# A change to a kernel

A Trainium2 kernel in raw Bass. Each change is traced through the code before it is run; then its result is given, and at the end why.

## The inputs

From the reference program:

~~~python
kernel_name = 'mk_xattn_ffn_d1_seqx_r8_b5b2c8'
~~~

The reference program's inputs, by name, type and shape:

~~~text
x: float32 [8, 128, 512]
ctx_4096: float32 [8, 128, 512]
pos_BxS2: int32 [8, 128]
mask_BxSxS2_ik0: int32 [8, 128, 128]
L0_xattn_Wq: float32 [512, 4096]
L0_xattn_Wk: float32 [512, 1024]
L0_xattn_Wv: float32 [512, 1024]
L0_xattn_Wo: float32 [4096, 512]
L0_ffn_router_weight: float32 [64, 512]
L0_ffn_router_bias: float32 [64]
L0_ffn_expert_bias: float32 [64, 512]
~~~

## The kernel

This version passes the check below. Parts that the changes do not touch are left out, as marked.

~~~python
from contextlib import ExitStack
import numpy as np
import concourse.bass as bass
from concourse import mybir
F32 = mybir.dt.float32
F32R = mybir.dt.float32r
BF16 = mybir.dt.bfloat16
I32 = mybir.dt.int32
ALU = mybir.AluOpType
ACT = mybir.ActivationFunctionType
X_AXIS = mybir.AxisListType.X
B, S, E = 8, 128, 512
KV, GH, D = 8, 4, 128
NX, TOP = 64, 8
MAX_POS, THETA = 512, 10000.0
EPS = 1e-5
SCALE = float(D) ** -0.5
MASKED = -(2.0**100)
P = 128
W = 512
C = E // P
T = B * S
HALF = D // 2
HB = W // S
NH = T // W
KB = KV // GH
STEPS = KV * B
QT = KV * NH * GH
AHEAD = 7
FIRST = 2
U_K = 0
U_V = U_K + KV * NH
U_Q = U_V + KB * B
X_AFTER = 5
KEYS = [(0, 0), (1, 0), (0, 1), (1, 1)] + [(g, half) for g in range(2, KV) for half in range(NH)]
RA, RB = 2, 4
A_Q = KV
B_O = KB * C
FF = 4
WK = 4
def xattn_ffn(nc, x, ctx, pos, mask, rope, wq, wk, wv, wo, router, router_bias, expert_bias, out):
    with ExitStack() as stack:
        kib = 1024
        base = -(-nc.sbuf_base // 32) * 32
        def at(name, cols, dt, offset, parts=P):
            return nc.alloc_sbuf_tensor_at(name, [parts] + cols, dt, offset=base + int(offset * kib))
        def bank(name):
            return stack.enter_context(nc.psum_tensor(name, [P, W], F32))
        def sem(name):
            return stack.enter_context(nc.semaphore(name))
        xT_hi = at("xT_hi", [C, T], F32R, 0)
        xT_lo = at("xT_lo", [C, T], F32R, 16)
        resid = at("resid", [B, E], F32, 32)
# ... lines 54 to 58 left out
        table = at("table", [B, 2 * D], F32, 90)
        mask_in = at("mask_in", [B, S], I32, 98)
        ctx_in = at("ctx_in", [C, T], F32, 74)
        ff_x = at("ff_x", [FF, E], F32, 58)
        ff_xT = at("ff_xT", [E], F32, 66)
        ff_out = at("ff_out", [2, E], F32, 68)
        ff_exp = at("ff_exp", [NX], F32, 72)
        ff_prob = at("ff_prob", [NX], F32, 72.25)
        ff_rest = at("ff_rest", [NX], F32, 72.5)
        ff_kept = at("ff_kept", [NX], F32, 72.75)
        ff_keptT = at("ff_keptT", [S], F32, 73, NX)
        wv_hi = [at("wv0_hi", [C, W], F32R, 122), at("wv1_hi", [C, W], F32R, 138)]
        wv_lo = [at("wv0_lo", [C, W], F32R, 130), at("wv1_lo", [C, W], F32R, 146)]
        wq_hi = at("wq_hi", [GH, C, D], F32R, 122)
# ... lines 73 to 90 left out
        x_norm = at("x_norm", [2, E], F32, 198)
        ident = at("ident", [P], F32, 202)
        routerT = at("routerT", [C, NX], F32, 202.5)
        ebias = at("ebias", [E], F32, 203.5, NX)
        ones = at("ones", [P], F32, 206.75, 1)
        rbias = at("rbias", [NX], F32, 205.5, 1)
        pos_in = at("pos_in", [B], I32, 205.75)
        pos_wrap = at("pos_wrap", [B], F32, 205.8125)
        pos_sum = at("pos_sum", [B], F32, 205.875)
# ... lines 100 to 104 left out
        power = at("power", [B], F32, 206.3125)
# ... lines 106 to 108 left out
        ff_stats = at("ff_stats", [6], F32, 206.4375)
        ff_mv = at("ff_mv", [2], F32, 206.46875)
        ff_var = at("ff_var", [1], F32, 206.5)
        ff_rstd = at("ff_rstd", [1], F32, 206.53125)
        ff_negmax = at("ff_negmax", [1], F32, 206.5625)
        ff_sum = at("ff_sum", [1], F32, 206.59375)
        ff_rsum = at("ff_rsum", [1], F32, 206.625)
        ff_top = at("ff_top", [TOP], F32, 206.65625)
        ff_wsum = at("ff_wsum", [2], F32, 206.6875)
        warm = at("warm", [1], F32, 206.71875)
        assert base + int(207.25 * kib) <= nc.sbuf_usable_end
        proj = [bank("proj0"), bank("proj1")]
        score = [bank("score0"), bank("score1")]
        probT = bank("probT")
        attnT = bank("attnT")
        outp = [bank("outp0"), bank("outp1")]
        key_banks = proj + outp
        table_bank = [score[0], score[1], probT, attnT]
        mixes = [[(proj[1], slice(0, E))]] * (B - 2) + [[(score[1], slice(0, E))],
                                                        [(score[0], slice(0, E // 2)), (probT, slice(E // 2, E))]]
        x_bank = [probT, attnT]
        dma_a = [sem(f"dma_a{i}") for i in range(RA)]
        dma_b = [sem(f"dma_b{i}") for i in range(RB)]
# ... lines 132 to 140 left out
        ones_done = sem("ones_done")
# ... lines 142 to 159 left out
        proj_free = sem("proj_free")
# ... lines 161 to 175 left out
        pt_lo = sem("pt_lo")
# ... lines 177 to 182 left out
        acc_done = sem("acc_done")
        f_stats = sem("f_stats")
        f_mv = sem("f_mv")
        f_var = sem("f_var")
        f_rstd = sem("f_rstd")
        f_x = sem("f_x")
        f_xT = sem("f_xT")
        f_xTs = sem("f_xTs")
        f_logit = sem("f_logit")
        f_max = sem("f_max")
        f_exp = sem("f_exp")
        f_rsum = sem("f_rsum")
        f_prob = sem("f_prob")
        f_top = sem("f_top")
        f_rest = sem("f_rest")
        f_kept = sem("f_kept")
        f_wsum = sem("f_wsum")
        f_keptT = sem("f_keptT")
        f_keptTs = sem("f_keptTs")
        f_mix = sem("f_mix")
        f_scaled = sem("f_scaled")
        f_added = sem("f_added")
        f_out = sem("f_out")
        def projection_bank(u):
            return key_banks[u % len(key_banks)] if u < U_V else proj[u % 2]
        block = stack.enter_context(nc.Block())
        def wait_ring(eng, sems, r, ring):
            r0, g, per = r if isinstance(r, tuple) else (r, 0, 0)
            eng.wait_ge(sems[r0 % ring], 16 * (r0 // ring + 1) + g * (16 * per // ring))
        def heads(tile):
            return tile.rearrange("p (h k) -> p h k", h=GH)
        def chunks(tile):
            return tile.rearrange("p (c k) -> p c k", c=C)
        @block.sync
        def _(sp):
            def load_wo(g, h):
                sp.wait_ge(b_lo, B_O - RB + h + 1 + g * GH)
                sp.dma_start(ring_b[:, h, :], wo[bass.ds(g * (GH * D) + h * D, D), :]).then_inc(dma_b[h % RB], 16)
            def load_wq(g, h):
                sp.wait_ge(a_lo, A_Q - RA + h + 1 + g * GH)
                sp.dma_start(ring_a[:, h % RA, :], wq[bass.ds(g * (GH * P) + h * P, P), :]).then_inc(dma_a[h % RA], 16)
            def load_wv(i):
                half, c = i // C, i % C
                sp.dma_start(ring_b[:, i % RB, :], wv[c * P:(c + 1) * P, half * W:(half + 1) * W]).then_inc(dma_b[i % RB], 16)
            for half in range(NH):
                sp.dma_start(ring_a[:, half, :], wk[half]).then_inc(dma_a[half], 16)
                for c in range(C):
                    cols = slice(half * W, (half + 1) * W)
                    sp.dma_start(ctx_in[:, c, cols], ctx[c * P:(c + 1) * P, cols]).then_inc(dma_ctx[half * C + c], 16)
            for r in range(RA, KV):
                sp.wait_ge(a_lo, r - RA + 1)
                sp.dma_start(ring_a[:, r % RA, :], wk[r]).then_inc(dma_a[r % RA], 16)
                if r == RA + 1:
                    sp.wait_ge(dma_table[B - 1], 16)
                    for half in range(NH):
                        rows = slice(half * HB, (half + 1) * HB)
                        sp.dma_start(resid[:, rows, :], x[rows].rearrange("b s e -> s b e")).then_inc(dma_x[half], 16)
                if r == RA + 2:
                    sp.dma_start(mask_in[:, :, :], mask).then_inc(dma_mask, 16)
                    sp.dma_start(routerT[:, :, :], router).then_inc(dma_router, 16)
                    sp.dma_start(ebias[:, :], expert_bias).then_inc(dma_ffn, 16)
                    sp.dma_start(rbias[:, :], router_bias.unsqueeze(0)).then_inc(dma_ffn, 16)
                if r == RA + 3:
                    for i in range(RB):
                        load_wv(i)
            for i in range(RB, KB * C):
                sp.wait_ge(b_lo, i - RB + 1)
                load_wv(i)
            load_wq(0, 0)
            load_wq(0, 1)
            for h in range(GH):
                load_wo(0, h)
            load_wq(0, 2)
            load_wq(0, 3)
            load_wq(1, 0)
            load_wq(1, 1)
            def stream(g):
                for h in range(GH):
                    load_wo(g + 1, h)
                load_wq(g + 1, 2)
                load_wq(g + 1, 3)
            with sp.Fori(0, KV - 2) as g:
                stream(g)
                load_wq(g + 2, 0)
                load_wq(g + 2, 1)
            stream(KV - 2)
            for b in range(B):
                for i, (_, cols) in enumerate(mixes[b]):
                    sp.wait_ge(f_out, b + i + 1)
                    sp.dma_start(out[b, :, cols], ff_out[:, b % 2, cols]).then_inc(dma_out[b % 2], 16)
            for i, stored in enumerate(dma_out):
                sp.wait_ge(stored, 16 * sum(len(mixes[b]) for b in range(i, B, 2)))
        @block.gpsimd
        def _(pool):
            def rotate(k, half):
                k0, g, per = k
                pool.wait_ge(rot_done, k0 + 1 + g * per)
                pool.tensor_tensor(rot[:, k0 % 2, :], rot[:, k0 % 2, :], sinT[:, half * W:(half + 1) * W],
                                   ALU.mult).then_inc(sin_done, 1)
            def lo_a(dst, hi, slot, count):
                pool.wait_ge(a_hi, count)
                pool.tensor_tensor(dst, chunks(ring_a[:, slot, :]), hi.bitcast(F32), ALU.subtract).then_inc(a_lo, 1)
            def lo_b(dst, hi, slot, count):
                pool.wait_ge(b_hi, count)
                pool.tensor_tensor(dst, ring_b[:, slot, :], hi.bitcast(F32), ALU.subtract).then_inc(b_lo, 1)
            pool.memset(ident[:, :], 0.0).then_inc(ident_done, 1)
            pool.memset(power[:, :], -0.5).then_inc(power_done, 1)
            pool.memset(ones[:, :], 1.0).then_inc(ones_done, 1)
            pool.wait_ge(ident_done, 1)
            pool.affine_select(out=ident[:, :], in_=ident[:, :], compare_op=ALU.not_equal, fill=1.0, base=0,
                               pattern=[[-1, P]], channel_multiplier=1).then_inc(ident_done, 1)
            pool.wait_ge(pos_done, 1)
            for b in range(B):
                pool.indirect_dma_start(table[:, b, :], None, rope,
# ... lines 297 to 315 left out
            def soften(p, count):
                pool.wait_ge(rsum_done, count)
                pool.tensor_tensor(probs[:, p], probs[:, p], rsum[:, p, :].unsqueeze(2).broadcast_to([P, GH, S]),
                                   ALU.mult).then_inc(soft_done, 1)
            def lo_v(g, b, first):
                n = b + g * B
                pool.wait_ge(vhi_done, n + 1)
                if not (first and b < 2):
                    pool.wait_ge(pv_done, n - 1)
                pool.tensor_tensor(v_lo[:, b % 2, :], values[:, b, bass.ds(g * D, D)], v_hi[:, b % 2, :].bitcast(F32),
                                   ALU.subtract).then_inc(vlo_done, 1)
            for j in range(AHEAD):
                rotate((KV * NH + j, 0, 0), j // GH % NH)
# ... lines 329 to 334 left out
            def step(g, b, first=False, last=False):
                n = b + g * B
                if not (first and b < 2):
                    lo_v(g, b, first)
                if not (first and b == 0) and not (last and b + AHEAD - 1 >= B):
                    rotate((KV * NH + AHEAD - 1 + b, g, B), (b + AHEAD - 1) // GH % NH)
                if b < GH and not last:
                    lo_a(wq_lo[:, b], wq_hi[:, b], b % RA, A_Q + GH + b + 1 + g * GH)
                if b == 0 and not first:
                    for h in range(GH):
                        lo_b(wo_lo[:, h, :], wo_hi[:, h, :], h, KB * C + h + 1 + g * GH)
                if last:
                    ffn(b)
                if first and b == 0:
                    lo_v(0, 1, True)
                if not (last and b + FIRST >= B):
                    soften(b % 2, n + FIRST + 1)
            def ffn(b):
                if b >= 3:
                    ffn_add(b - 3)
                if 1 <= b < B + 1:
                    ffn_rstd(b - 1)
            def ffn_rstd(b):
                pool.wait_ge(f_var, b + 1)
                if b >= 1:
                    pool.wait_ge(f_x, b)
                pool.tensor_tensor(ff_rstd[:, :], ff_var[:, :], power[:, 0:1], ALU.pow).then_inc(f_rstd, 1)
            def ffn_add(b):
                pool.wait_ge(f_scaled, b + 1)
                pool.tensor_tensor(resid[:, b, :], ff_x[:, b % FF, :], resid[:, b, :], ALU.add).then_inc(f_added, 1)
            for b in range(B):
                step(0, b, first=True)
            with pool.Fori(1, KV - 1) as g:
# ... lines 368 to 374 left out
        def _(act):
            def swap_halves(u, k):
# ... lines 377 to 381 left out
                act.activation(rot[0:HALF, k0 % 2, :], bank[HALF:P, :], ACT.Copy)
                act.activation(rot[HALF:P, k0 % 2, :], bank[0:HALF, :], ACT.Copy).then_inc(rot_done, 1)
            def hi_a(dst, slot):
                act.activation(dst, chunks(ring_a[:, slot, :]), ACT.Copy).then_inc(a_hi, 1)
            def hi_b(dst, slot):
                act.activation(dst, ring_b[:, slot, :], ACT.Copy).then_inc(b_hi, 1)
            def hi_x(b):
                act.wait_ge(x_ps, b + 1)
                act.activation(xT_hi[:, :, b * S:(b + 1) * S], chunks(x_bank[b % 2][:, :]), ACT.Copy).then_inc(x_hi, 1)
# ... lines 391 to 393 left out
            def copy_table(half):
                for kind, dst in enumerate((cosT, sinT)):
                    i = 2 * half + kind
                    act.wait_ge(table_ps, i + 1)
                    act.activation(dst[:, half * W:(half + 1) * W], table_bank[i][:, :], ACT.Copy).then_inc(table_done, 1)
# ... lines 399 to 435 left out
            def hi_v(g, b, first):
                if not (first and b < 2):
                    act.wait_ge(pv_done, b + g * B - 1)
                act.activation(v_hi[:, b % 2, :], values[:, b, bass.ds(g * D, D)], ACT.Copy).then_inc(vhi_done, 1)
# ... lines 440 to 444 left out
            def hi_wo(g, h):
                wait_ring(act, dma_b, (B_O + h, g, GH), RB)
                hi_b(wo_hi[:, h, :], h)
# ... lines 448 to 457 left out
            def step(g, b, first=False, last=False):
                n = b + g * B
                if not (first and b == 0):
                    if not (last and b + AHEAD - 1 >= B):
                        swap_halves((U_Q + AHEAD - 1 + b, g, B), KV * NH + AHEAD - 1 + b)
                    if not (first and b == 1):
                        hi_v(g, b, first)
                        hi_p(n, False)
                if b < GH and not last:
                    wait_ring(act, dma_a, (A_Q + GH + b, g, GH), RA)
                    act.wait_ge(proj_done, U_Q + GH + b + 1 + g * B)
                    hi_a(wq_hi[:, b], b % RA)
                if b == 0 and not first:
                    for h in range(GH):
                        act.wait_ge(o_done, n * GH - GH + h + 1)
                        hi_wo(g, h)
                if last:
                    ffn(b, 0)
                if not (last and b + FIRST >= B) and not (first and b == 0):
                    exps(b % 2, n + FIRST + 1)
                act.wait_ge(pv_done, n + 1)
                if not (first and b == 0):
                    act.wait_ge(o_done, n * GH)
                act.activation(oT_hi[:, :], attnT[:, :], ACT.Copy).then_inc(ot_hi, 1)
                if first and b == 0:
                    hi_v(0, 1, True)
                    hi_p(1, False)
                    exps(0, FIRST + 1)
                if last:
                    ffn(b, 1)
            def ffn(b, part):
                if part == 0 and b >= 3:
                    ffn_scale(b - 3)
                if part == 0 and b >= 2:
                    ffn_xT(b - 2)
                if part == 0 and b >= 3:
                    ffn_kept(b - 3)
                if part == 1 and b >= 2:
                    ffn_exp(b - 2)
            def ffn_xT(b):
                act.wait_ge(f_xT, b + 1)
                if b >= 1:
                    act.wait_ge(f_logit, b)
                act.activation(ff_xT[:, :], proj[0][:, :], ACT.Copy).then_inc(f_xTs, 1)
            def ffn_scale(b):
                act.wait_ge(f_wsum, b + 1)
                act.activation(ff_x[:, b % FF, :], ff_x[:, b % FF, :], ACT.Copy,
                               scale=ff_wsum[:, b % 2:b % 2 + 1]).then_inc(f_scaled, 1)
            def ffn_exp(b):
                act.wait_ge(f_max, b + 1)
                if b >= 1:
                    act.wait_ge(f_prob, b)
                act.activation(ff_exp[:, :], proj[0][:, 0:NX], ACT.Exp, bias=ff_negmax[:, :],
                               accum_out=ff_sum[:, :]).then_inc(f_exp, 1)
            def ffn_kept(b):
                act.wait_ge(f_keptT, b + 1)
                if b >= 1:
                    act.wait_ge(f_mix, b)
                act.activation(ff_keptT[:, :], mixes[b][0][0][0:NX, 0:S], ACT.Copy).then_inc(f_keptTs, 1)
            for b in range(B):
                step(0, b, first=True)
            with act.Fori(1, KV - 1) as g:
# ... lines 520 to 526 left out
            ffn_kept(B - 2)
            ffn_scale(B - 2)
            ffn_exp(B - 1)
            ffn_scale(B - 1)
            ffn_kept(B - 1)
        @block.vector
        def _(dve):
            def times_cos(u, k, g, per, dst, half):
                dve.wait_ge(rot_done, k + 1 + g * per)
                dve.tensor_tensor(dst, projection_bank(u)[:, :], cosT[:, half * W:(half + 1) * W],
                                  ALU.mult).then_inc(proj_free, 1)
            def add_rotated(u, k, g, per, dst):
                dve.wait_ge(sin_done, k + 1 + g * per)
                dve.wait_ge(proj_free, u + 1 + g * per)
                dve.tensor_tensor(dst, dst, rot[:, k % 2, :], ALU.add).then_inc(rope_done, 1)
            dve.wait_ge(dma_pos, 16)
            dve.tensor_scalar(pos_wrap[:, :], pos_in[:, :], 0.0, float(MAX_POS), ALU.is_lt, ALU.mult).then_inc(pos_wrapped, 1)
            dve.wait_ge(pos_wrapped, 1)
            dve.tensor_tensor(pos_sum[:, :], pos_in[:, :], pos_wrap[:, :], ALU.add).then_inc(pos_summed, 1)
            dve.wait_ge(pos_summed, 1)
            dve.tensor_scalar(pos_idx[:, :], pos_sum[:, :], 0.0, float(MAX_POS - 1), ALU.max, ALU.min).then_inc(pos_done, 1)
            for half in range(NH):
                dve.wait_ge(a_hi, half + 1)
                dve.tensor_tensor(wk_lo[:, half], chunks(ring_a[:, half, :]), wk_hi[:, half].bitcast(F32), ALU.subtract).then_inc(a_lo, 1)
                for c in range(C):
                    cols = slice(half * W, (half + 1) * W)
                    dve.wait_ge(ctx_hi, half * C + c + 1)
                    dve.tensor_tensor(ctxT_lo[:, c, cols], ctx_in[:, c, cols], ctxT_hi[:, c, cols].bitcast(F32),
                                      ALU.subtract).then_inc(ctx_lo, 1)
            for k, (g, half) in enumerate(KEYS):
                dst = kT[:, g, half * W:(half + 1) * W]
# ... lines 558 to 569 left out
            def copy_values(i):
                half, b = i // B, i % B
                dve.wait_ge(proj_done, U_V + i + 1)
                dve.tensor_copy(values[:, b, half * W:(half + 1) * W], proj[i % 2][:, :]).then_inc(proj_free, 1)
# ... lines 574 to 630 left out
            def accumulate(b, count, first):
                dve.wait_ge(o_done, count * GH)
                if not first:
                    dve.wait_ge(acc_done, count - B)
                dve.tensor_tensor(resid[:, b, :], resid[:, b, :], outp[b % 2][:, :], ALU.add).then_inc(acc_done, 1)
# ... lines 636 to 654 left out
            def step(g, b, first=False, last=False):
                n = b + g * B
                ahead = not (last and b + FIRST >= B)
                if ahead:
                    mask_scores(b % 2, (b + FIRST) % B, n + FIRST + 1)
                query = not (last and b + AHEAD - 1 >= B)
                if query:
                    if not (first and b + AHEAD - 1 < 2 * GH):
                        dve.wait_ge(qk_done, ((b + AHEAD - 1) // GH - 1) * GH + g * B)
                    rope_query(b + AHEAD - 1, g, 0)
                if last:
                    ffn(b, 0)
                if not (first and b == 1):
                    lo_p(n)
                if ahead:
                    row_max(b % 2, n + FIRST + 1)
                if query:
                    rope_query(b + AHEAD - 1, g, 1)
                accumulate((b - 1) % B, n, first)
                if last:
                    ffn(b, 1)
                if ahead:
                    invert_sums(b % 2, n + FIRST + 1)
                lo_o(n)
                if last:
                    ffn(b, 2)
            def ffn(b, part):
                if part == 0 and b >= 3:
                    ffn_keep(b - 3)
                if part == 1 and b >= 1:
                    ffn_stats(b - 1)
                if part == 2 and b >= 2:
                    ffn_max(b - 2)
                if part == 2 and b >= 1:
                    ffn_norm(b - 1)
                if part == 2 and b >= 3:
                    ffn_out(b - 3)
            def ffn_stats(b):
                dve.wait_ge(acc_done, B * (KV - 1) + b + 1)
                dve.bn_stats(ff_stats[:, :], resid[:, b, :]).then_inc(f_stats, 1)
                dve.wait_ge(f_stats, b + 1)
                if b >= 1:
                    dve.wait_ge(f_x, b)
                dve.bn_aggr(ff_mv[:, :], ff_stats[:, :]).then_inc(f_mv, 1)
                dve.wait_ge(f_mv, b + 1)
                if b >= 1:
                    dve.wait_ge(f_rstd, b)
                dve.tensor_scalar(ff_var[:, :], ff_mv[:, 1:2], EPS, None, ALU.add).then_inc(f_var, 1)
            def ffn_norm(b):
                dve.wait_ge(f_rstd, b + 1)
                if b >= FF:
                    dve.wait_ge(f_xT, b - FF + 1)
                    dve.wait_ge(f_added, b - FF + 1)
                dve.tensor_scalar(ff_x[:, b % FF, :], resid[:, b, :], ff_mv[:, 0:1], ff_rstd[:, :],
                                  ALU.subtract, ALU.mult).then_inc(f_x, 1)
            def ffn_max(b):
                dve.wait_ge(f_logit, b + 1)
                if b >= 1:
                    dve.wait_ge(f_exp, b)
                dve.tensor_reduce(ff_negmax[:, :], proj[0][:, 0:NX], X_AXIS, ALU.max, negate=True).then_inc(f_max, 1)
            def ffn_keep(b):
                dve.wait_ge(f_exp, b + 1)
                dve.reciprocal(ff_rsum[:, :], ff_sum[:, :]).then_inc(f_rsum, 1)
                dve.wait_ge(f_rsum, b + 1)
                dve.tensor_scalar(ff_prob[:, :], ff_exp[:, :], ff_rsum[:, :], None, ALU.mult).then_inc(f_prob, 1)
                dve.wait_ge(f_prob, b + 1)
                dve.max(ff_top[:, :], ff_prob[:, :]).then_inc(f_top, 1)
                dve.wait_ge(f_top, b + 1)
                dve.match_replace(ff_rest[:, :], ff_top[:, :], ff_prob[:, :], 0.0).then_inc(f_rest, 1)
                if b >= 2:
                    dve.wait_ge(f_scaled, b - 1)
                dve.tensor_reduce(ff_wsum[:, b % 2:b % 2 + 1], ff_top[:, :], X_AXIS, ALU.add).then_inc(f_wsum, 1)
                dve.wait_ge(f_rest, b + 1)
                if b >= 1:
                    dve.wait_ge(f_keptT, b)
                dve.tensor_tensor(ff_kept[:, :], ff_prob[:, :], ff_rest[:, :], ALU.subtract).then_inc(f_kept, 1)
            def ffn_out(b):
                dve.wait_ge(f_added, b + 1)
                if b >= 2:
                    dve.wait_ge(dma_out[b % 2], 16 * (b // 2))
                for i, (bank, cols) in enumerate(mixes[b]):
                    dve.wait_ge(f_mix, b + i + 1)
                    dve.tensor_tensor(ff_out[:, b % 2, cols], resid[:, b, cols], bank[:, cols], ALU.add).then_inc(f_out, 1)
            for b in range(1, B):
                step(0, b, first=True)
            with dve.Fori(1, KV - 1) as g:
# ... lines 741 to 745 left out
            accumulate(B - 1, STEPS, False)
            ffn(B, 1)
            ffn_max(B - 2)
            ffn_norm(B - 1)
            ffn_keep(B - 2)
            ffn_out(B - 3)
            ffn_max(B - 1)
# ... lines 753 to 756 left out
        def _(pe):
# ... lines 758 to 762 left out
            def three(ps, pairs):
                for i, operands in enumerate(pairs):
                    last = pair(ps, operands, i == 0, i == len(pairs) - 1)
                return last
# ... lines 767 to 811 left out
            def project_query(b0, g):
                h, half = b0 % GH, b0 // GH % NH
                if half == 0:
                    pe.wait_ge(a_lo, A_Q + b0 // B * GH + h + 1 + g * GH)
                pe.wait_ge(proj_free, U_Q + b0 - 1 + g * B)
                cols = slice(half * W, (half + 1) * W)
                three(proj[b0 % 2][:, :], [(wq_hi[:, h, c, :], wq_lo[:, h, c, :],
                                            xT_hi[:, c, cols], xT_lo[:, c, cols]) for c in range(C)]).then_inc(proj_done, 1)
# ... lines 820 to 829 left out
            def step(g, b, first=False, last=False):
                n = b + g * B
                if not (last and b + FIRST >= B):
                    scores(b + FIRST, g)
                pe.wait_ge(soft_done, n + 1)
                if not (first and b == 0):
                    pe.wait_ge(pt_lo, n)
                for h in range(GH):
                    ins = pe.transpose(probT[:, h * S:(h + 1) * S], probs[:, b % 2, h, :], ident[:, :])
                ins.then_inc(pt_done, 1)
                if not (first and b == 0):
                    output((b - 1) % B, n - 1, first and b < 3, b == 1, g, (lambda: ffn(b, 0)) if last else None)
                if first and b == 0:
                    project_query(AHEAD, 0)
                pe.wait_ge(pt_lo, n + 1)
                pe.wait_ge(vlo_done, n + 1)
                if not (first and b == 0):
                    pe.wait_ge(ot_lo, n)
                three(attnT[:, :], [(v_hi[:, b % 2, :], v_lo[:, b % 2, :], pT_hi[:, :], pT_lo[:, :])]).then_inc(pv_done, 1)
                if not (last and b + AHEAD >= B) and not (first and b == 0):
                    project_query(b + AHEAD, g)
                if last:
                    ffn(b, 1)
            def output(b, n, first, fresh, g, before_last=None):
                pe.wait_ge(ot_lo, n + 1)
                if not first:
                    pe.wait_ge(acc_done, n - 1)
                for h in range(GH):
                    if fresh:
                        pe.wait_ge(b_lo, KB * C + h + 1 + g * GH)
                    cols = slice(h * S, (h + 1) * S)
                    w = (wo_hi[:, h, :], wo_lo[:, h, :])
                    if before_last and h == GH - 1:
                        before_last()
                    pe.matmul(outp[b % 2][:, :], oT_hi[:, cols], w[0], start=h == 0, stop=False)
                    pe.matmul(outp[b % 2][:, :], oT_hi[:, cols], w[1], start=False, stop=False)
                    pe.matmul(outp[b % 2][:, :], oT_lo[:, cols], w[0], start=False, stop=h == GH - 1).then_inc(o_done, 1)
            def ffn(b, part):
                if part == 0 and b >= 2:
                    ffn_xT(b - 2)
                if part == 0 and b >= 3:
                    ffn_kept(b - 3)
                if part == 1 and b >= 2:
                    ffn_logits(b - 2)
                if part == 1 and b >= 3:
                    ffn_mix(b - 3)
            def ffn_xT(b):
                pe.wait_ge(f_x, b + 1)
                if b == 0:
                    pe.wait_ge(proj_free, U_Q + QT - 1)
                else:
                    pe.wait_ge(f_exp, b)
                for c in range(C):
                    last = pe.transpose(proj[0][:, c * P:(c + 1) * P], ff_x[:, b % FF, c * P:(c + 1) * P], ident[:, :])
                last.then_inc(f_xT, 1)
            def ffn_logits(b):
                pe.wait_ge(f_xTs, b + 1)
                if b == 0:
                    pe.wait_ge(dma_router, 16)
                    pe.wait_ge(ones_done, 1)
                    pe.wait_ge(dma_ffn, 32)
                for c in range(C):
                    pe.matmul(proj[0][:, 0:NX], ff_xT[:, c * P:(c + 1) * P], routerT[:, c, :], start=c == 0, stop=False)
                pe.matmul(proj[0][:, 0:NX], ones[:, :], rbias[:, :], start=False, stop=True).then_inc(f_logit, 1)
            def ffn_kept(b):
                pe.wait_ge(f_kept, b + 1)
                if b == 0:
                    pe.wait_ge(proj_free, U_Q + QT)
                elif b < B - 2:
                    pe.wait_ge(f_out, b)
                else:
                    pe.wait_ge(exp_done, STEPS)
                    pe.wait_ge(pt_lo, STEPS)
                pe.transpose(mixes[b][0][0][0:NX, 0:S], ff_kept[:, :], ident[:, :]).then_inc(f_keptT, 1)
            def ffn_mix(b):
                pe.wait_ge(f_keptTs, b + 1)
                for bank, cols in mixes[b]:
                    pe.matmul(bank[:, cols], ff_keptT[:, :], ebias[:, cols], start=True, stop=True).then_inc(f_mix, 1)
            for j in range(AHEAD):
                if j % GH == 0:
                    pe.wait_ge(x_lo, (j // GH + 1) * HB)
# ... lines 911 to 930 left out
def rope_table():
    inv = (np.float32(1.0) / np.float32(THETA) ** (np.arange(0, D, 2, dtype=np.float32) / np.float32(D))).astype(np.float32)
    angle = np.arange(MAX_POS, dtype=np.float32)[:, None] * inv[None, :]
    cos, sin = np.cos(angle), np.sin(angle)
    return np.concatenate([cos, cos, -sin, sin], axis=1).astype(np.float32)
def kernel(x, ctx_4096, pos_BxS2, mask_BxSxS2_ik0, L0_xattn_Wq, L0_xattn_Wk, L0_xattn_Wv, L0_xattn_Wo,
# ... lines 937 to 939 left out
    def tiled(w, n):
        return w.reshape(C, P, n, D).transpose(2, 1, 0, 3).reshape(n, P, C * D)
# ... lines 942 to 957 left out
    ins = [nc.dram_tensor(k, a.shape, mybir.dt.from_np(a.dtype), kind="ExternalInput").ap() for k, a in arrays.items()]
    out = nc.dram_tensor("out", (B, S, E), F32, kind="ExternalOutput").ap()
# ... lines 960 to 962 left out
~~~

## The check

Each version is built for the chip and then run in the instruction-level simulator with its race detector on. The run must end, and the outputs must be finite and agree with the reference within bounds. A version can fail by a data race, a semaphore race, a deadlock, NaN or inf, wrong values, a read of memory that it has not written, or a refusal by the build. The simulator fills memory that was never written with NaN and refuses most reads of bytes that still belong to an earlier tile.

## Change 1, to the kernel above

~~~diff
--- before.py
+++ after.py
@@ -36,7 +36,7 @@
 RA, RB = 2, 4
 A_Q = KV
 B_O = KB * C
-FF = 4
+FF = 2
 WK = 4
 def xattn_ffn(nc, x, ctx, pos, mask, rope, wq, wk, wv, wo, router, router_bias, expert_bias, out):
     with ExitStack() as stack:
@@ -59,14 +59,19 @@
         table = at("table", [B, 2 * D], F32, 90)
         mask_in = at("mask_in", [B, S], I32, 98)
         ctx_in = at("ctx_in", [C, T], F32, 74)
-        ff_x = at("ff_x", [FF, E], F32, 58)
+        ff_y = at("ff_y", [FF, E], F32, 58)
+        ff_eb_hi = at("ff_eb_hi", [E], F32R, 62)
+        ff_eb_lo = at("ff_eb_lo", [E], F32R, 64)
         ff_xT = at("ff_xT", [E], F32, 66)
         ff_out = at("ff_out", [2, E], F32, 68)
-        ff_exp = at("ff_exp", [NX], F32, 72)
-        ff_prob = at("ff_prob", [NX], F32, 72.25)
-        ff_rest = at("ff_rest", [NX], F32, 72.5)
-        ff_kept = at("ff_kept", [NX], F32, 72.75)
-        ff_keptT = at("ff_keptT", [S], F32, 73, NX)
+        ff_logit = at("ff_logit", [NX], F32, 72)
+        ff_exp = at("ff_exp", [FF, NX], F32, 72.25)
+        ff_rest = at("ff_rest", [FF, NX], F32, 72.75)
+        ff_kept = at("ff_kept", [NX], F32, 73.25)
+        ff_split = at("ff_split", [2, NX], F32R, 73.5)
+        ff_splitT = at("ff_splitT", [S], F32R, 74)
+        ff_colsum = at("ff_colsum", [NX], F32, 74.5)
+        ff_shift = at("ff_shift", [2, NX], F32, 74.75)
         wv_hi = [at("wv0_hi", [C, W], F32R, 122), at("wv1_hi", [C, W], F32R, 138)]
         wv_lo = [at("wv0_lo", [C, W], F32R, 130), at("wv1_lo", [C, W], F32R, 146)]
         wq_hi = at("wq_hi", [GH, C, D], F32R, 122)
@@ -91,9 +96,9 @@
         x_norm = at("x_norm", [2, E], F32, 198)
         ident = at("ident", [P], F32, 202)
         routerT = at("routerT", [C, NX], F32, 202.5)
-        ebias = at("ebias", [E], F32, 203.5, NX)
-        ones = at("ones", [P], F32, 206.75, 1)
-        rbias = at("rbias", [NX], F32, 205.5, 1)
+        ebias = at("ebias", [E], F32, 203.5)
+        ones = at("ones", [P], F32, 206.75)
+        rbias = at("rbias", [NX], F32, 205.5)
         pos_in = at("pos_in", [B], I32, 205.75)
         pos_wrap = at("pos_wrap", [B], F32, 205.8125)
         pos_sum = at("pos_sum", [B], F32, 205.875)
@@ -109,12 +114,16 @@
         ff_stats = at("ff_stats", [6], F32, 206.4375)
         ff_mv = at("ff_mv", [2], F32, 206.46875)
         ff_var = at("ff_var", [1], F32, 206.5)
-        ff_rstd = at("ff_rstd", [1], F32, 206.53125)
-        ff_negmax = at("ff_negmax", [1], F32, 206.5625)
-        ff_sum = at("ff_sum", [1], F32, 206.59375)
-        ff_rsum = at("ff_rsum", [1], F32, 206.625)
+        ff_rstd = at("ff_rstd", [2], F32, 206.53125)
+        ff_mr = at("ff_mr", [2], F32, 206.5625)
+        ff_negmax = at("ff_negmax", [1], F32, 206.59375)
+        ff_sum = at("ff_sum", [FF], F32, 206.625)
         ff_top = at("ff_top", [TOP], F32, 206.65625)
-        ff_wsum = at("ff_wsum", [2], F32, 206.6875)
+        ff_kept_sum = at("ff_kept_sum", [1], F32, 206.6875)
+        ff_rsum = at("ff_rsum", [FF], F32, 75.25)
+        ff_weight = at("ff_weight", [1], F32, 75.28125)
+        ff_scale = at("ff_scale", [2], F32, 75.3125)
+        ff_bias = at("ff_bias", [2], F32, 75.34375)
         warm = at("warm", [1], F32, 206.71875)
         assert base + int(207.25 * kib) <= nc.sbuf_usable_end
         proj = [bank("proj0"), bank("proj1")]
@@ -124,8 +133,7 @@
         outp = [bank("outp0"), bank("outp1")]
         key_banks = proj + outp
         table_bank = [score[0], score[1], probT, attnT]
-        mixes = [[(proj[1], slice(0, E))]] * (B - 2) + [[(score[1], slice(0, E))],
-                                                        [(score[0], slice(0, E // 2)), (probT, slice(E // 2, E))]]
+        mixes = [proj[1]] * (B - 2) + [score[1], score[0]]
         x_bank = [probT, attnT]
         dma_a = [sem(f"dma_a{i}") for i in range(RA)]
         dma_b = [sem(f"dma_b{i}") for i in range(RB)]
@@ -185,23 +193,32 @@
         f_mv = sem("f_mv")
         f_var = sem("f_var")
         f_rstd = sem("f_rstd")
-        f_x = sem("f_x")
+        f_mr = sem("f_mr")
+        f_shift = sem("f_shift")
+        f_colsum = sem("f_colsum")
+        f_colsums = sem("f_colsums")
+        f_ebhi = sem("f_ebhi")
+        f_eblo = sem("f_eblo")
         f_xT = sem("f_xT")
         f_xTs = sem("f_xTs")
+        f_raw = sem("f_raw")
         f_logit = sem("f_logit")
         f_max = sem("f_max")
         f_exp = sem("f_exp")
         f_rsum = sem("f_rsum")
-        f_prob = sem("f_prob")
         f_top = sem("f_top")
         f_rest = sem("f_rest")
         f_kept = sem("f_kept")
-        f_wsum = sem("f_wsum")
+        f_khi = sem("f_khi")
+        f_klo = sem("f_klo")
+        f_ksum = sem("f_ksum")
+        f_weight = sem("f_weight")
+        f_scale = sem("f_scale")
+        f_bias = sem("f_bias")
+        f_y = sem("f_y")
         f_keptT = sem("f_keptT")
         f_keptTs = sem("f_keptTs")
         f_mix = sem("f_mix")
-        f_scaled = sem("f_scaled")
-        f_added = sem("f_added")
         f_out = sem("f_out")
         def projection_bank(u):
             return key_banks[u % len(key_banks)] if u < U_V else proj[u % 2]
@@ -240,8 +257,9 @@
                 if r == RA + 2:
                     sp.dma_start(mask_in[:, :, :], mask).then_inc(dma_mask, 16)
                     sp.dma_start(routerT[:, :, :], router).then_inc(dma_router, 16)
-                    sp.dma_start(ebias[:, :], expert_bias).then_inc(dma_ffn, 16)
-                    sp.dma_start(rbias[:, :], router_bias.unsqueeze(0)).then_inc(dma_ffn, 16)
+                    sp.dma_start(ebias[0:NX, :], expert_bias).then_inc(dma_ffn, 16)
+                    sp.dma_start(ebias[NX:2 * NX, :], expert_bias).then_inc(dma_ffn, 16)
+                    sp.dma_start(rbias[:, :], router_bias.unsqueeze(0).broadcast_to([P, NX])).then_inc(dma_ffn, 16)
                 if r == RA + 3:
                     for i in range(RB):
                         load_wv(i)
@@ -267,11 +285,10 @@
                 load_wq(g + 2, 1)
             stream(KV - 2)
             for b in range(B):
-                for i, (_, cols) in enumerate(mixes[b]):
-                    sp.wait_ge(f_out, b + i + 1)
-                    sp.dma_start(out[b, :, cols], ff_out[:, b % 2, cols]).then_inc(dma_out[b % 2], 16)
+                sp.wait_ge(f_out, b + 1)
+                sp.dma_start(out[b], ff_out[:, b % 2, :]).then_inc(dma_out[b % 2], 16)
             for i, stored in enumerate(dma_out):
-                sp.wait_ge(stored, 16 * sum(len(mixes[b]) for b in range(i, B, 2)))
+                sp.wait_ge(stored, 16 * len(range(i, B, 2)))
         @block.gpsimd
         def _(pool):
             def rotate(k, half):
@@ -343,6 +360,9 @@
                 if b == 0 and not first:
                     for h in range(GH):
                         lo_b(wo_lo[:, h, :], wo_hi[:, h, :], h, KB * C + h + 1 + g * GH)
+                if last and b == 0:
+                    pool.wait_ge(f_ebhi, 1)
+                    pool.tensor_tensor(ff_eb_lo[:, :], ebias[:, :], ff_eb_hi[:, :].bitcast(F32), ALU.subtract).then_inc(f_eblo, 1)
                 if last:
                     ffn(b)
                 if first and b == 0:
@@ -351,17 +371,31 @@
                     soften(b % 2, n + FIRST + 1)
             def ffn(b):
                 if b >= 3:
-                    ffn_add(b - 3)
+                    ffn_weight(b - 3)
                 if 1 <= b < B + 1:
                     ffn_rstd(b - 1)
             def ffn_rstd(b):
                 pool.wait_ge(f_var, b + 1)
+                if b >= 2:
+                    pool.wait_ge(f_bias, b - 1)
+                pool.tensor_tensor(ff_rstd[:, b % 2:b % 2 + 1], ff_var[:, :], power[:, 0:1], ALU.pow).then_inc(f_rstd, 1)
+                pool.wait_ge(f_rstd, b + 1)
+                pool.tensor_tensor(ff_mr[:, b % 2:b % 2 + 1], ff_mv[:, 0:1], ff_rstd[:, b % 2:b % 2 + 1], ALU.mult).then_inc(f_mr, 1)
+            def ffn_weight(b):
+                pool.wait_ge(f_ksum, b + 1)
+                pool.wait_ge(f_rsum, b + 1)
                 if b >= 1:
-                    pool.wait_ge(f_x, b)
-                pool.tensor_tensor(ff_rstd[:, :], ff_var[:, :], power[:, 0:1], ALU.pow).then_inc(f_rstd, 1)
-            def ffn_add(b):
-                pool.wait_ge(f_scaled, b + 1)
-                pool.tensor_tensor(resid[:, b, :], ff_x[:, b % FF, :], resid[:, b, :], ALU.add).then_inc(f_added, 1)
+                    pool.wait_ge(f_bias, b)
+                pool.tensor_tensor(ff_weight[:, :], ff_kept_sum[:, :], ff_rsum[:, b % FF:b % FF + 1], ALU.mult).then_inc(f_weight, 1)
+                pool.wait_ge(f_weight, b + 1)
+                pool.wait_ge(f_rstd, b + 1)
+                pool.wait_ge(f_mr, b + 1)
+                if b >= 2:
+                    pool.wait_ge(f_y, b - 1)
+                pool.tensor_scalar(ff_scale[:, b % 2:b % 2 + 1], ff_weight[:, :], ff_rstd[:, b % 2:b % 2 + 1], 1.0,
+                                   ALU.mult, ALU.add).then_inc(f_scale, 1)
+                pool.tensor_scalar(ff_bias[:, b % 2:b % 2 + 1], ff_weight[:, :], ff_mr[:, b % 2:b % 2 + 1], -1.0,
+                                   ALU.mult, ALU.mult).then_inc(f_bias, 1)
             for b in range(B):
                 step(0, b, first=True)
             with pool.Fori(1, KV - 1) as g:
@@ -471,6 +505,12 @@
                     for h in range(GH):
                         act.wait_ge(o_done, n * GH - GH + h + 1)
                         hi_wo(g, h)
+                if last and b == 0:
+                    act.wait_ge(dma_ffn, 48)
+                    act.activation(ff_eb_hi[:, :], ebias[:, :], ACT.Copy).then_inc(f_ebhi, 1)
+                if last and b == 2:
+                    act.wait_ge(f_colsum, 1)
+                    act.activation(ff_colsum[:, :], proj[1][:, 0:NX], ACT.Copy, scale=-1.0).then_inc(f_colsums, 1)
                 if last:
                     ffn(b, 0)
                 if not (last and b + FIRST >= B) and not (first and b == 0):
@@ -487,33 +527,37 @@
                     ffn(b, 1)
             def ffn(b, part):
                 if part == 0 and b >= 3:
-                    ffn_scale(b - 3)
+                    ffn_kept(b - 3)
                 if part == 0 and b >= 2:
                     ffn_xT(b - 2)
                 if part == 0 and b >= 3:
-                    ffn_kept(b - 3)
+                    ffn_scale(b - 3)
                 if part == 1 and b >= 2:
                     ffn_exp(b - 2)
             def ffn_xT(b):
                 act.wait_ge(f_xT, b + 1)
                 if b >= 1:
-                    act.wait_ge(f_logit, b)
+                    act.wait_ge(f_raw, b)
                 act.activation(ff_xT[:, :], proj[0][:, :], ACT.Copy).then_inc(f_xTs, 1)
             def ffn_scale(b):
-                act.wait_ge(f_wsum, b + 1)
-                act.activation(ff_x[:, b % FF, :], ff_x[:, b % FF, :], ACT.Copy,
-                               scale=ff_wsum[:, b % 2:b % 2 + 1]).then_inc(f_scaled, 1)
+                act.wait_ge(f_scale, b + 1)
+                act.wait_ge(f_bias, b + 1)
+                if b >= FF:
+                    act.wait_ge(f_out, b - FF + 1)
+                act.activation(ff_y[:, b % FF, :], resid[:, b, :], ACT.Identity,
+                               bias=ff_bias[:, b % 2:b % 2 + 1], scale=ff_scale[:, b % 2:b % 2 + 1]).then_inc(f_y, 1)
             def ffn_exp(b):
                 act.wait_ge(f_max, b + 1)
-                if b >= 1:
-                    act.wait_ge(f_prob, b)
-                act.activation(ff_exp[:, :], proj[0][:, 0:NX], ACT.Exp, bias=ff_negmax[:, :],
-                               accum_out=ff_sum[:, :]).then_inc(f_exp, 1)
+                if b >= FF:
+                    act.wait_ge(f_kept, b - FF + 1)
+                    act.wait_ge(f_rsum, b - FF + 1)
+                act.activation(ff_exp[:, b % FF, :], ff_logit[:, :], ACT.Exp, bias=ff_negmax[:, :],
+                               accum_out=ff_sum[:, b % FF:b % FF + 1]).then_inc(f_exp, 1)
             def ffn_kept(b):
                 act.wait_ge(f_keptT, b + 1)
                 if b >= 1:
                     act.wait_ge(f_mix, b)
-                act.activation(ff_keptT[:, :], mixes[b][0][0][0:NX, 0:S], ACT.Copy).then_inc(f_keptTs, 1)
+                act.activation(ff_splitT[:, :], mixes[b][:, 0:S], ACT.Copy).then_inc(f_keptTs, 1)
             for b in range(B):
                 step(0, b, first=True)
             with act.Fori(1, KV - 1) as g:
@@ -527,8 +571,8 @@
             ffn_kept(B - 2)
             ffn_scale(B - 2)
             ffn_exp(B - 1)
+            ffn_kept(B - 1)
             ffn_scale(B - 1)
-            ffn_kept(B - 1)
         @block.vector
         def _(dve):
             def times_cos(u, k, g, per, dst, half):
@@ -685,8 +729,6 @@
                     ffn_stats(b - 1)
                 if part == 2 and b >= 2:
                     ffn_max(b - 2)
-                if part == 2 and b >= 1:
-                    ffn_norm(b - 1)
                 if part == 2 and b >= 3:
                     ffn_out(b - 3)
             def ffn_stats(b):
@@ -694,47 +736,55 @@
                 dve.bn_stats(ff_stats[:, :], resid[:, b, :]).then_inc(f_stats, 1)
                 dve.wait_ge(f_stats, b + 1)
                 if b >= 1:
-                    dve.wait_ge(f_x, b)
+                    dve.wait_ge(f_mr, b)
                 dve.bn_aggr(ff_mv[:, :], ff_stats[:, :]).then_inc(f_mv, 1)
                 dve.wait_ge(f_mv, b + 1)
                 if b >= 1:
                     dve.wait_ge(f_rstd, b)
                 dve.tensor_scalar(ff_var[:, :], ff_mv[:, 1:2], EPS, None, ALU.add).then_inc(f_var, 1)
-            def ffn_norm(b):
+            def ffn_max(b):
+                dve.wait_ge(f_mr, b + 1)
+                if b == 0:
+                    dve.wait_ge(f_colsums, 1)
+                    dve.wait_ge(dma_ffn, 48)
+                dve.scalar_tensor_tensor(ff_shift[:, b % 2, :], ff_colsum[:, :], ff_mr[:, b % 2:b % 2 + 1], rbias[:, :],
+                                         ALU.mult, ALU.add).then_inc(f_shift, 1)
+                dve.wait_ge(f_shift, b + 1)
                 dve.wait_ge(f_rstd, b + 1)
-                if b >= FF:
-                    dve.wait_ge(f_xT, b - FF + 1)
-                    dve.wait_ge(f_added, b - FF + 1)
-                dve.tensor_scalar(ff_x[:, b % FF, :], resid[:, b, :], ff_mv[:, 0:1], ff_rstd[:, :],
-                                  ALU.subtract, ALU.mult).then_inc(f_x, 1)
-            def ffn_max(b):
-                dve.wait_ge(f_logit, b + 1)
+                dve.wait_ge(f_raw, b + 1)
                 if b >= 1:
                     dve.wait_ge(f_exp, b)
-                dve.tensor_reduce(ff_negmax[:, :], proj[0][:, 0:NX], X_AXIS, ALU.max, negate=True).then_inc(f_max, 1)
+                dve.scalar_tensor_tensor(ff_logit[:, :], proj[0][:, 0:NX], ff_rstd[:, b % 2:b % 2 + 1], ff_shift[:, b % 2, :],
+                                         ALU.mult, ALU.add).then_inc(f_logit, 1)
+                dve.wait_ge(f_logit, b + 1)
+                dve.tensor_reduce(ff_negmax[:, :], ff_logit[:, :], X_AXIS, ALU.max, negate=True).then_inc(f_max, 1)
             def ffn_keep(b):
+                exp, rest = ff_exp[:, b % FF, :], ff_rest[:, b % FF, :]
                 dve.wait_ge(f_exp, b + 1)
-                dve.reciprocal(ff_rsum[:, :], ff_sum[:, :]).then_inc(f_rsum, 1)
-                dve.wait_ge(f_rsum, b + 1)
-                dve.tensor_scalar(ff_prob[:, :], ff_exp[:, :], ff_rsum[:, :], None, ALU.mult).then_inc(f_prob, 1)
-                dve.wait_ge(f_prob, b + 1)
-                dve.max(ff_top[:, :], ff_prob[:, :]).then_inc(f_top, 1)
+                dve.max(ff_top[:, :], exp).then_inc(f_top, 1)
                 dve.wait_ge(f_top, b + 1)
-                dve.match_replace(ff_rest[:, :], ff_top[:, :], ff_prob[:, :], 0.0).then_inc(f_rest, 1)
+                dve.match_replace(rest, ff_top[:, :], exp, 0.0).then_inc(f_rest, 1)
                 if b >= 2:
-                    dve.wait_ge(f_scaled, b - 1)
-                dve.tensor_reduce(ff_wsum[:, b % 2:b % 2 + 1], ff_top[:, :], X_AXIS, ALU.add).then_inc(f_wsum, 1)
+                    dve.wait_ge(f_out, b - 1)
+                dve.reciprocal(ff_rsum[:, b % FF:b % FF + 1], ff_sum[:, b % FF:b % FF + 1]).then_inc(f_rsum, 1)
                 dve.wait_ge(f_rest, b + 1)
+                dve.tensor_tensor(ff_kept[:, :], exp, rest, ALU.subtract).then_inc(f_kept, 1)
+                if b >= 1:
+                    dve.wait_ge(f_weight, b)
+                dve.tensor_reduce(ff_kept_sum[:, :], ff_top[:, :], X_AXIS, ALU.add).then_inc(f_ksum, 1)
+                dve.wait_ge(f_kept, b + 1)
                 if b >= 1:
                     dve.wait_ge(f_keptT, b)
-                dve.tensor_tensor(ff_kept[:, :], ff_prob[:, :], ff_rest[:, :], ALU.subtract).then_inc(f_kept, 1)
+                dve.tensor_copy(ff_split[:, 0, :], ff_kept[:, :]).then_inc(f_khi, 1)
+                dve.wait_ge(f_khi, b + 1)
+                dve.tensor_tensor(ff_split[:, 1, :], ff_kept[:, :], ff_split[:, 0, :].bitcast(F32), ALU.subtract).then_inc(f_klo, 1)
             def ffn_out(b):
-                dve.wait_ge(f_added, b + 1)
+                dve.wait_ge(f_y, b + 1)
                 if b >= 2:
                     dve.wait_ge(dma_out[b % 2], 16 * (b // 2))
-                for i, (bank, cols) in enumerate(mixes[b]):
-                    dve.wait_ge(f_mix, b + i + 1)
-                    dve.tensor_tensor(ff_out[:, b % 2, cols], resid[:, b, cols], bank[:, cols], ALU.add).then_inc(f_out, 1)
+                dve.wait_ge(f_mix, b + 1)
+                dve.scalar_tensor_tensor(ff_out[:, b % 2, :], mixes[b][:, :], ff_rsum[:, b % FF:b % FF + 1], ff_y[:, b % FF, :],
+                                         ALU.mult, ALU.add).then_inc(f_out, 1)
             for b in range(1, B):
                 step(0, b, first=True)
             with dve.Fori(1, KV - 1) as g:
@@ -746,7 +796,6 @@
             accumulate(B - 1, STEPS, False)
             ffn(B, 1)
             ffn_max(B - 2)
-            ffn_norm(B - 1)
             ffn_keep(B - 2)
             ffn_out(B - 3)
             ffn_max(B - 1)
@@ -848,6 +897,8 @@
                 three(attnT[:, :], [(v_hi[:, b % 2, :], v_lo[:, b % 2, :], pT_hi[:, :], pT_lo[:, :])]).then_inc(pv_done, 1)
                 if not (last and b + AHEAD >= B) and not (first and b == 0):
                     project_query(b + AHEAD, g)
+                if last and b + AHEAD == B:
+                    ffn_colsum()
                 if last:
                     ffn(b, 1)
             def output(b, n, first, fresh, g, before_last=None):
@@ -873,38 +924,43 @@
                     ffn_logits(b - 2)
                 if part == 1 and b >= 3:
                     ffn_mix(b - 3)
+            def ffn_colsum():
+                pe.wait_ge(dma_router, 16)
+                pe.wait_ge(ones_done, 1)
+                pe.wait_ge(proj_free, U_Q + QT)
+                for c in range(C):
+                    last = pe.matmul(proj[1][:, 0:NX], ones[:, :], routerT[:, c, :], start=c == 0, stop=c == C - 1)
+                last.then_inc(f_colsum, 1)
             def ffn_xT(b):
-                pe.wait_ge(f_x, b + 1)
+                pe.wait_ge(acc_done, B * (KV - 1) + b + 1)
                 if b == 0:
                     pe.wait_ge(proj_free, U_Q + QT - 1)
                 else:
-                    pe.wait_ge(f_exp, b)
+                    pe.wait_ge(f_logit, b)
                 for c in range(C):
-                    last = pe.transpose(proj[0][:, c * P:(c + 1) * P], ff_x[:, b % FF, c * P:(c + 1) * P], ident[:, :])
+                    last = pe.transpose(proj[0][:, c * P:(c + 1) * P], resid[:, b, c * P:(c + 1) * P], ident[:, :])
                 last.then_inc(f_xT, 1)
             def ffn_logits(b):
                 pe.wait_ge(f_xTs, b + 1)
+                for c in range(C):
+                    last = pe.matmul(proj[0][:, 0:NX], ff_xT[:, c * P:(c + 1) * P], routerT[:, c, :], start=c == 0, stop=c == C - 1)
+                last.then_inc(f_raw, 1)
+            def ffn_kept(b):
+                pe.wait_ge(f_klo, b + 1)
                 if b == 0:
-                    pe.wait_ge(dma_router, 16)
-                    pe.wait_ge(ones_done, 1)
-                    pe.wait_ge(dma_ffn, 32)
-                for c in range(C):
-                    pe.matmul(proj[0][:, 0:NX], ff_xT[:, c * P:(c + 1) * P], routerT[:, c, :], start=c == 0, stop=False)
-                pe.matmul(proj[0][:, 0:NX], ones[:, :], rbias[:, :], start=False, stop=True).then_inc(f_logit, 1)
-            def ffn_kept(b):
-                pe.wait_ge(f_kept, b + 1)
-                if b == 0:
-                    pe.wait_ge(proj_free, U_Q + QT)
+                    pe.wait_ge(f_colsums, 1)
                 elif b < B - 2:
                     pe.wait_ge(f_out, b)
                 else:
                     pe.wait_ge(exp_done, STEPS)
-                    pe.wait_ge(pt_lo, STEPS)
-                pe.transpose(mixes[b][0][0][0:NX, 0:S], ff_kept[:, :], ident[:, :]).then_inc(f_keptT, 1)
+                pe.transpose(mixes[b][:, 0:S], ff_split[:, :, :].rearrange("p a k -> p (a k)").bitcast(F32), ident[:, :]).then_inc(f_keptT, 1)
             def ffn_mix(b):
                 pe.wait_ge(f_keptTs, b + 1)
-                for bank, cols in mixes[b]:
-                    pe.matmul(bank[:, cols], ff_keptT[:, :], ebias[:, cols], start=True, stop=True).then_inc(f_mix, 1)
+                if b == 0:
+                    pe.wait_ge(f_ebhi, 1)
+                    pe.wait_ge(f_eblo, 1)
+                pe.matmul(mixes[b][:, :], ff_splitT[:, :], ff_eb_hi[:, :], start=True, stop=False)
+                pe.matmul(mixes[b][:, :], ff_splitT[:, :], ff_eb_lo[:, :], start=False, stop=True).then_inc(f_mix, 1)
             for j in range(AHEAD):
                 if j % GH == 0:
                     pe.wait_ge(x_lo, (j // GH + 1) * HB)
~~~

### Trace

1. Hunks in order.
- FF goes 4→2.
- SBUF: ff_x/ff_prob/ff_keptT/ff_wsum go. ff_y (58), ff_eb_hi/lo (62, 64), ff_logit, ff_exp and ff_rest with FF slots, ff_split, ff_splitT (74), ff_colsum, ff_shift, ff_rsum, ff_weight, ff_scale and ff_bias (up to 75.375) come.
- ebias, ones and rbias take 128 partitions; ff_rstd and ff_mr have two slots.
- mixes becomes one bank per batch: proj[1], then score[1], score[0].
- Semaphores: f_x, f_prob, f_wsum, f_scaled, f_added go; fourteen come.
- SP: three dma_ffn loads; one store per batch.
- Pool: ff_eb_lo, a two-part ffn_rstd, ffn_weight for ffn_add.
- ACT: ff_eb_hi, ff_colsum, Identity into ff_y, reordered ffn.
- DVE: ffn_norm gone; ffn_max, ffn_keep, ffn_out rewritten.
- PE: ffn_colsum; transposes straight from resid; F32R mix.

2. Layout. ff_y is 2·2048 B, 58–62. ff_exp 72.25–72.75, ff_rest to 73.25, ff_kept to 73.5, ff_split (512 B) to 74, ff_splitT to 74.5, ff_colsum to 74.75, ff_shift to 75.25, then 32-byte slots. Nothing overlaps inside the set. The range from 74 lies on ctx_in, whose last printed readers are the ctx_hi/ctx_lo passes before the keys. The names in lines 54–58 are left out, so any other tenant is not judged. At 206.53–206.69 every tensor fits its 32-byte step; ones ends at 207.25, the asserted limit.

3. Arithmetic. Is the algebra the same? ff_shift = (−colsum)·mean·rstd + rbias; logit = raw·rstd + shift, which is the normalised product. scale = w·rstd + 1 and bias = −w·mean·rstd give x + w·(x−mean)·rstd. Unnormalised exps are scaled by ff_rsum in ffn_weight and ffn_out. The mix contracts 128 rows, kept-hi over kept-lo, against ebias loaded twice (`ebias[0:NX]`, `ebias[NX:2 * NX]`), hi then lo. All four products appear once. Values agree.

4. Colsum. PE issues it in the last group at b=1 and waits `proj_free, U_Q + QT` = 32+64 = 96. The last query unit (b0=7, bank proj[1]) is projected at b=0 and freed by times_cos at DVE b=1, which itself waits rot_done, so ACT's reads of that bank are over. PE reaches colsum after pv_done, whose pt_lo comes from DVE's lo_p in that step; rope_query's body is left out, yet what is printed in that step needs nothing later from PE. ACT reads proj[1] at b=2 after f_colsum; PE's ffn_kept(0) waits f_colsums. Bank ordered.

5. proj[0]. Transposes of batch b wait acc_done 56+b+1, exactly the count after accumulate at step b+1. For b=1 f_logit≥1 covers DVE's read of the raw logits. ACT's copy waits f_xT and f_raw≥b before overwriting ff_xT. ffn_logits waits f_xTs. The dma_router and ones_done waits removed from ffn_logits now stand in ffn_colsum, earlier on the same queue. With ffn_add gone, no one writes resid during these reads.

6. Statistics slots. ffn_rstd(2) waits f_bias≥1, so weight(0) has read slot 0; weight(0) waited f_ksum 1, after f_exp 1, after DVE's use of ff_rstd and ff_mr in ffn_max(0). Thus DVE readers are covered as well. In Pool's ffn, weight(b−3) precedes rstd(b−1), so f_bias is supplied in time. bn_aggr(b) waits f_mr≥b, covering Pool's read of ff_mv. RAW on Pool is closed by `pool.wait_ge(f_rstd, b + 1)` and `f_weight`.

7. ffn_keep. Does max(b) overwrite ff_top under ksum(b−1)? f_exp b+1 comes from ACT after ffn_scale(b−1) in program order, and that waited f_scale b, hence f_ksum b. ff_kept: the same ACT order passes ffn_kept(b−1), which waited f_keptT, hence f_klo. ff_rsum slot: f_out≥b−1. ff_kept_sum: f_weight≥b. ff_split: f_keptT≥b. ffn_exp(2) waits f_kept≥1 and f_rsum≥1 for its slot. Each overwrite has a wait.

8. Mix. ff_eb_hi is written at ACT b=0 after dma_ffn 48, the sum of three loads, so the wait is for all. Pool waits f_ebhi; PE waits both at b=0. ff_splitT reuse waits f_mix≥b. PE's kept(b) waits f_out≥b for proj[1]. Batches 6 and 7 go to score[1] and score[0] after exp_done 64; the dropped pt_lo wait guarded probT, no longer used. The two matmuls start and continue one whole bank, as the Trainium skill's PSUM page requires of a group.

9. Deadlock, middle trip b=5. ACT's ffn part opens with ffn_kept(2), needing f_keptT 3. PE first does ffn_xT(3), which needs f_logit 3 (DVE step 4), then kept(2), which needs f_klo 3 (DVE step 5 part 0) and f_out 2 (DVE step 4). DVE part 0 needs f_exp 3 (ACT step 4), f_weight 2 and f_keptT 2, all earlier. ACT's ffn_scale(2) needs Pool weight(2), which needs f_ksum 3 from that same part 0, and precedes rstd(4). No cycle.

10. Tail. Printed DVE order is stats(7), max(6), keep(6), out(5), max(7). exp(7) follows scale(6), which needs f_out 5, from step 7. scale(7) needs f_out 6, from out(5). Moving ffn_kept(7) before scale(7) needs f_klo 8 after exp(7). Pool's closing lines are left out; its guard `1 <= b < B + 1` suits calls of ffn beyond B, and whether they name ffn_add cannot be seen.

11. Legality. scalar_tensor_tensor has one PSUM input in ffn_max and in ffn_out; the Trainium skill's PSUM page allows one per VectorE instruction. Pool touches only SBUF. F32R operands ff_splitT, ff_eb_hi and ff_eb_lo are written as F32R by ACT or Pool. The transpose is F32 by bitcast, [128,128]. Stores: dma_out gets 16 per batch, and ffn_out(4) waits 32 on slot 0, right.

12. Forecast. No fault followed from the printed lines. The riskiest access is PE's reuse of proj[1] for colsum, closed by `pe.wait_ge(proj_free, U_Q + QT)` and f_colsums; remaining doubt is in unseen tenants of 62–75.4 KiB and the unseen tails. A pass is expected.

Verdict before the run: it passes the check (chance of passing: 82 in 100).

### Result

The version passed the check. It also gave the right result on a Trainium2 chip.

## Why change 1 passed

A near version deadlocked:

~~~text
DeadlockException: Deadlock detected!
simulate(): machine quiescent with 7 timeline(s) still parked — deadlock:
  Core 0: DVE waits for ACT, ACT waits for PE, PE waits for DVE.
  The program has branches, so an instruction said to be still to come may never run.
  Core 0: DVE is stuck at I-2439 (EventSemaphore, just before kernel.py:664): exp_done (Sem161) is 58 and must be >= 59. ACT I-1537 (Activation, kernel.py:467) would add 1, but comes 5 instructions after I-1531, where ACT is stuck; 5 more instructions would add to it.
[cut]
~~~

From that version to this one:

~~~diff
--- before.py
+++ after.py
@@ -509,4 +509,5 @@
                     act.wait_ge(dma_ffn, 48)
                     act.activation(ff_eb_hi[:, :], ebias[:, :], ACT.Copy).then_inc(f_ebhi, 1)
+                if last and b == 2:
                     act.wait_ge(f_colsum, 1)
                     act.activation(ff_colsum[:, :], proj[1][:, 0:NX], ACT.Copy, scale=-1.0).then_inc(f_colsums, 1)
~~~

One place that breaks easily is where ACT waits for `f_colsum`. ACT is one in-order queue, so a wait placed there holds every later ACT instruction. That rule decides the case.

PE issues `ffn_colsum()` only under `b + AHEAD == B`, so at b=1 of the last group, and first waits `proj_free` ≥ 32+64 = 96. The 96th increment comes from query unit 7, which DVE handles in its step 1.

The near version put the ACT wait under `b == 0`, ahead of `exps(0, 59)`. DVE's step 0 needs those sums for `invert_sums(b % 2, n + FIRST + 1)`, with 56+2+1 = 59. The message shows this: `exp_done` is 58 and must be ≥ 59, and the ACT instruction that would add 1 comes after the one where ACT is stuck. DVE cannot reach step 1, so PE cannot reach colsum. The waits of ACT and PE are cut from the message; ACT's is the one that the diff moves, and PE's is likely `ot_lo` ≥ 57 in `output`, which `lo_o` of DVE step 0 supplies after the stuck wait.

The line `if last and b == 2:` keeps it right. By then ACT has issued `swap_halves` for unit 7, the exps counted 59 and 60, and the `oT_hi` copies of steps 0 and 1, so everything colsum needs from ACT is already issued.

The chip run also gave the right result.

The trace in hindsight. The forecast was right. Step 4 came nearest: it placed colsum at PE b=1, recounted `proj_free` as 96, and put ACT's read at b=2. It tested the bank order, though, and never asked what ACT's wait holds back; the deadlock trip in step 9 was taken at b=5, past the colsum handoff. So the risk the near version exposes was closed only in part. Steps 2, 4 and 10 leaned on left-out lines: other tenants of the reused SBUF range, the body of `rope_query`, and Pool's tail. The pass settles those doubts for this version.

To carry over. When a change makes an in-order engine wait for a result that another engine produces in a later step, list what the waiting engine still owes before that step, and check that the producer's chain needs none of it.
